# A change to a kernel

A Trainium2 kernel in raw Bass. Each change is traced through the code before it is run; then its result is given, and at the end why.

## The inputs

From the reference program:

~~~python
kernel_name = 'mk_seq_preln_d1_jaxref_r8_5037b3'
~~~

The reference program's inputs, by name, type and shape:

~~~text
L0_attn_x: float32 [8, 512, 128]
L0_attn_norm_w: float32 [128]
L0_attn_Wq: float32 [128, 128]
L0_attn_Wk: float32 [128, 128]
L0_attn_Wv: float32 [128, 128]
L0_attn_Wqf: float32 [8, 16]
L0_attn_Wkf: float32 [8, 16]
L0_attn_Wout: float32 [256, 128]
L0_ffn_gate_W: float32 [128, 8]
L0_ffn_mlp_W1: float32 [4, 128, 512]
L0_ffn_mlp_b1: float32 [4, 512]
L0_ffn_mlp_W2: float32 [4, 512, 128]
L0_ffn_mlp_b2: float32 [4, 128]
L0_ffn_kan_ln_g0: float32 [4, 128]
L0_ffn_kan_ln_b0: float32 [4, 128]
L0_ffn_kan_sl_W0: float32 [4, 1024, 256]
L0_ffn_kan_sl_b0: float32 [4, 256]
L0_ffn_kan_ln_g1: float32 [4, 256]
L0_ffn_kan_ln_b1: float32 [4, 256]
L0_ffn_kan_sl_W1: float32 [4, 2048, 128]
L0_ffn_kan_sl_b1: float32 [4, 128]
~~~

## The kernel

This version passes the check below. Parts that the changes do not touch are left out, as marked.

~~~python
from contextlib import ExitStack
import concourse.bass as bass
from concourse import mybir
ALU = mybir.AluOpType
ACT = mybir.ActivationFunctionType
AX = mybir.AxisListType
F32 = mybir.dt.float32
F16 = mybir.dt.float16
BF16 = mybir.dt.bfloat16
I32 = mybir.dt.int32
P = 128
B, T, D = 8, 512, 128
H, DH, FEAT = 16, 8, 16
NT = T // P
WIN = 64
WQ = P + WIN
# ... lines 17 to 21 left out
F, F2, G = 512, 256, 8
TS = 512
Q4 = TS // P
SIGS = 4
STEPS = (G, 2 * G)
MROWS = 4
# ... lines 28 to 34 stand in the diff
SHIFT_ROW = SPREAD * KR
FRONT = ["hT", "q", "k", "u", "v"]
RING_STEPS = FRONT + ["max", "lin", "win", "mT", "ytr", "ycT", "out", "h2T", "logit", "rank", "total"]
SPLIT = ["q", "k", "u"]
SLOTS = 3
# ... lines 40 to 44 left out
def batch_steps(u, tail, front):
    series = {"L": iter([("lin", n, j, u) for n in range(NHG) for j in range(6)]),
              "M": iter([("max", n, j, u) for n in range(NHG) for j in range(NT)]),
              "W": iter([("win", n, j, u) for n in range(NHG, 2 * NHG) for j in range(NT)]),
              "P": iter([("pv", n, 0, u) for n in range(2 * NHG)]),
              "Y": iter([("ytr", 0, 0, u)])}
    steps = [("begin", 0, 0, u)]
# ... lines 52 to 73 left out
JOBS, _ = numbered(PROGRAM, len(FRONT))
def transformer_kernel(nc, x, norm_w, Wq, Wk, Wv, Wqf, Wkf, Wout, gate_W, mW1, mb1, mW2, mb2,
                       g0, b0, kW0, kb0, g1, b1, kW1, kb1, grid, out):
    with ExitStack() as ctx:
        def sb(name, shape, dt=F32):
            return ctx.enter_context(nc.sbuf_tensor(name, shape, dt))
        def sem(name):
            return ctx.enter_context(nc.semaphore(name))
# ... lines 82 to 104 left out
        vaug = sb("vaug", [P, 2, NT, H // 2, 48])
# ... lines 106 to 120 left out
        y_sb = sb("y_sb", [P, 2, T])
# ... lines 122 to 149 left out
        KB, BIASES = E2 * (F2 + D) // P, E2 * (F2 + 2 * D) // P
# ... lines 151 to 153 left out
        kprm = sb("kprm", [P, RECS, 27])
        mprm = sb("mprm", [P, RECS, F // P])
        mbias = sb("mbias", [3, 2, D], BF16)
        grec = sb("grec", [P, 2, RECS, Q4, 2], I32)
        srec = sb("srec", [P, 2, RECS, Q4, 2], I32)
        zst = sb("zst", [P, Q4, 6])
        zmv = sb("zmv", [P, Q4, 2])
        zc = sb("zc", [P, 6, Q4])
        kconst = sb("kconst", [P, 3, Q4])
        space = [stack[u][m][:].bitcast(F32) for u in range(2) for m in range(3)]
# ... lines 164 to 170 stand in the diff
            "p (a q d) -> p a q d", a=MROWS, q=Q4)
        k_res, m_res = (space[5][:, 2048 * z + 1024:2048 * (z + 1)].rearrange("p (a q d) -> p a q d", a=2, q=Q4)
                        for z in range(2))
        zn = space[6][:, 0:Q4 * F2].rearrange("p (q f) -> p q f", q=Q4)
        mw = [space[6][:, 1024 * (1 + z):1024 * (2 + z)] for z in range(2)]
        mxs = space[6][:, 3072:3072 + TS]
        gelu = space[7][:, 0:F // P * TS].rearrange("p (r n) -> p r n", r=F // P)
        ring = ctx.enter_context(nc.psum_tensor("ring", [P, SLOTS, 2, 512], F32))
        pv = ctx.enter_context(nc.psum_tensor("pv", [P, 2, 512], F32))
        m_banks = [ring[:, SLOTS - 1, bk, :] for bk in range(2)]
        hl_d = nc.dram_tensor("hl_d", [3, 2, P, T], F16, kind="Internal").ap()
        h2_d = nc.dram_tensor("h2_d", [TOK + TS, D], F32, kind="Internal").ap()
        n2_d = nc.dram_tensor("n2_d", [TOK + TS, D], F32, kind="Internal").ap()
        acc_d = nc.dram_tensor("acc_d", [TOK + TS, D], F32, kind="Internal").ap()
        slot_d = nc.dram_tensor("slot_d", [E * TOK, 2], I32, kind="Internal").ap()
        kp_d = nc.dram_tensor("kp_d", [E2, P, 27], F32, kind="Internal").ap()
# ... lines 187 to 241 left out
        k_w0, k_w1, k_x, m_w1, m_w2 = ([sem(f"{name}_{u}") for u in range(2)] for name in (
            "k_w0", "k_w1", "k_x", "m_w1", "m_w2"))
        m_x = [sem(f"m_x_{u}") for u in range(MROWS)]
        k_grec, k_srec, m_grec, m_srec = ([sem(f"{name}_{u}") for u in range(RECS)] for name in (
            "k_grec", "k_srec", "m_grec", "m_srec"))
        k_xT, k_hT, k_st2, k_st, k_cf, k_zn, k_y, k_add, k_added = (
            sem(name) for name in ("k_xT", "k_hT", "k_st2", "k_st", "k_cf", "k_zn", "k_y", "k_add", "k_added"))
        k_sig, k_bas, k_mm = ([sem(f"{name}{z}") for z in range(2)] for name in ("k_sig", "k_bas", "k_mm"))
        m_xT, m_xs, m_h, m_g, m_mm, m_y, m_add, m_added = (
            sem(name) for name in ("m_xT", "m_xs", "m_h", "m_g", "m_mm", "m_y", "m_add", "m_added"))
        pool_at = sem("pool_at")
# ... lines 253 to 271 left out
        def batch_no(b, per, off):
            return b * per + off
        def load_counts(eng):
            eng.wait_ge(table_ready, 1)
            return [eng.value_load(n_i[0:1, kind:kind + 1], min_val=0, max_val=TILES) for kind in range(3)]
        LEAD, LEAD_DMA, SLOTS_LEAD = 1, 16, 128
        TILE_LEAD = 4
        def tile_no(k, per=1, part=None, back=0):
            return k * per + ((TILE_LEAD - back) * per + (per if part is None else part))
        def tile_lead(eng, *sems):
# ... lines 282 to 288 stand in the diff
        blk = ctx.enter_context(nc.Block())
        @blk.sync
        def _(sp):
            sp.sem_inc(mrow_loaded, LEAD_DMA)
            sp.sem_inc(rows_stored, LEAD_DMA)
            for u in range(2):
                sp.sem_inc(x1_stored[u], LEAD_DMA)
            sp.dma_start(xb[:], x_rows[0]).then_inc(x_loaded, 16)
            for k, w in enumerate((Wq, Wk, Wv)):
# ... lines 298 to 317 left out
            sp.dma_start(grid_sb[:], grid.unsqueeze(0).to_broadcast([P, G])).then_inc(kp_loaded, 16)
# ... lines 319 to 345 left out
            for s in range(3):
                sp.wait_ge(lo_ready, s + 1)
                for part, half in enumerate((hi, lo)):
                    sp.dma_start(hl_d[s, part], half[:, s, :]).then_inc(first_stored[s], 16)
# ... lines 350 to 352 left out
            sp.sem_inc(hl_stored, 32)
# ... lines 354 to 356 left out
            for rows in (h2_d, n2_d, acc_d):
                sp.dma_start(rows[TOK:].rearrange("(p t) d -> p (t d)", p=P), zero_rows).then_inc(pads_stored, 16)
            sp.wait_ge(kp_ready, 2)
            sp.dma_start(kp_d.rearrange("e p c -> p e c"), kp_all[:]).then_inc(pads_stored, 16)
            at = 0
            for rows in (kb0_d, kb1_d, mb_d):
                n = rows.shape[1] // P
                sp.dma_start(rows.rearrange("c (p x) -> p c x", p=P), bias3[:, :, at:at + n]).then_inc(pads_stored, 16)
# ... lines 365 to 395 left out
            n_kind = load_counts(sp)
            def tile_expert(kind, k):
# ... lines 398 to 404 stand in the diff
                done = ((m_grec, k_grec) if for_gather else (m_srec, k_srec))[kind][u % RECS]
                sp.wait_ge(last_use, tile_no(k, back=RECS))
                sp.dma_start((grec if for_gather else srec)[:, kind, u % RECS],
# ... lines 408 to 414 stand in the diff
                sp.dma_start(w[:, 0:F], mW1[e].rearrange("a p n -> (a p) n")).then_inc(m_w1[u % 2], 16)
# ... lines 416 to 444 stand in the diff
                with sp.If(n_kind[kind] > 0):
                    load_records(kind, 0, 0, True)
            with sp.If(n_kind[0] > 0):
                load_mlp(0, 0)
                load_records(0, 0, 0, False)
# ... lines 450 to 459 stand in the diff
                            load_records(1, i, u + 3, True)
                        with sp.If(k + 1 < n_kind[0]):
# ... lines 462 to 468 left out
            sp.dma_start(out.rearrange("b t d -> (b t) d"), acc_d[0:TOK]).then_inc(copied, 16)
            sp.wait_ge(copied, 16)
        @blk.gpsimd
        def _(pool):
# ... lines 473 to 507 left out
            def normed():
                pool.sem_inc(pool_at, 1)
# ... lines 510 to 512 left out
                last.then_inc(hn_ready, 1)
            def residual(u):
# ... lines 515 to 517 left out
                last.then_inc(xres_ready, 1)
# ... lines 519 to 548 left out
            def batches():
                for s, n, j, b in PROGRAM:
                    if s == "lin" and j < 2:
                        job = JOBS[(s, n, j, b)]
                        pool.wait_ge(freed[job % SLOTS], fill_no(job))
                        pool.sem_inc(pool_at, 1)
# ... lines 555 to 560 left out
                    if s == "residual":
                        pool.wait_ge(x1_stored[1 - b % 2], (b + 1) // 2 * 16 + LEAD_DMA)
                        pool.sem_inc(pool_at, 1)
                        residual(1 - b % 2)
                    if s == "coef2":
# ... lines 566 to 568 left out
                        pool.sem_inc(pool_at, 1)
                        for t in range(NT):
                            last = pool.tensor_scalar(n2[:, t, :], res[:, b % 2, t, :], c2[:, 2, t:t + 1],
                                                      c2[:, 3, t:t + 1], ALU.mult, ALU.add)
                        last.then_inc(n2_ready, 1)
                    if s == "scatter":
                        pool.wait_ge(rec_ready, batch_no(b, 1, 1))
                        pool.sem_inc(pool_at, 1)
                        for t in range(NT):
                            for c in range(2):
                                pool.indirect_dma_start(
                                    slot_d, bass.IndirectOffsetOnAxis(ap=pos[:, t, c:c + 1], axis=0),
# ... lines 581 to 587 left out
            tile_lead(pool, (m_added, 1), (k_added, 1), (k_cf, 6))
            def gather(kind, i, u):
                source, rec_sem, xT_sem, x_sem, dst = ((h2_d, m_grec, m_xT, m_x, m_rows),
# ... lines 591 to 615 stand in the diff
                        (zc[:, 1, :], half, ALU.pow), (zc[:, 2, :], kconst[:, 1, :], ALU.mult),
                        (zmv[:, :, 0], zc[:, 3, :], ALU.mult), (zc[:, 4, :], minus, ALU.mult))):
                    pool.tensor_tensor(zc[:, c, :], a, b_, op).then_inc(k_cf, 1)
                    if c < 5:
                        pool.wait_ge(k_cf, tile_no(k, 6, c + 1))
# ... lines 621 to 625 left out
            with pool.If(n_kind[1] > 0):
                hidden_coefficients(0, 0)
# ... lines 628 to 637 stand in the diff
                            scatter_add(0, i, u + 1)
                        with pool.If(k + 3 < n_kind[1]):
# ... lines 640 to 648 left out
            pool.sem_inc(all_added, 1)
        @blk.scalar
        def _(act):
            act.sem_inc(y_out[1], LEAD)
            act.wait_ge(prep_mm, 1)
            act.activation(w_T[:], slot(0)[:, 0, 0:D], ACT.Copy).then_inc(act_prep, 1)
            act.wait_ge(prep_mm, 2)
            act.activation(w_u[:], slot(1)[:, 0, 0:D], ACT.Copy).then_inc(act_prep, 1)
            def front(s, bf, u, job):
                wait_filled(act, job)
                src = slot(job)
                if s == "hT":
                    act.activation(hT[:], src[:, 0, :], ACT.Copy).then_inc(freed[job % SLOTS], 1)
                if s in SPLIT:
                    if s == "q" and bf > 0:
                        act.wait_ge(hl_stored, bf * 32)
                    act.activation(hi[:, SPLIT.index(s), :], src[:, 0, :], ACT.Copy).then_inc(hi_ready, 1)
# ... lines 666 to 674 left out
            last.then_inc(stack1_zeroed, 1)
            act.wait_ge(pads_stored, PAD_DMAS)
            act.wait_ge(slots_stored, SLOTS_LEAD)
            def batches():
                for s, n, j, b in PROGRAM:
# ... lines 680 to 682 left out
                    if s == "mT":
# ... lines 684 to 688 left out
                        act.sem_inc(freed[job % SLOTS], 1)
# ... lines 690 to 715 left out
                    if s == "pv" and n % 4 == 3:
                        act.wait_ge(pv_done, batch_no(b, 8, LEAD + n + 1))
                        act.activation(y_sb[:, 1, :], pv[:, 1, :], ACT.Copy
# ... lines 719 to 728 left out
                        act.activation(sc[:, 7, :], sc[:, 6, :], ACT.Exp).then_inc(exp_ready, 1)
            batches()
# ... lines 731 to 745 stand in the diff
                else:
                    act.wait_ge(k_hT, tile_no(k))
                for g in steps:
                    f = g // G
                    act.wait_ge(k_bas[z], tile_no(k, STEPS[z], g + 1 - SIGS))
                    prm = kprm[:, u % RECS]
                    if z == 0:
                        src, scale, bias = pv[:, 0, :], prm[:, 0:1], prm[:, 1 + g:2 + g]
                    else:
                        src, scale, bias = ring[:, 1, f, :], prm[:, 9 + f:10 + f], prm[:, 11 + g:12 + g]
                    act.activation(sig[z][:, g % SIGS, :], src, ACT.Sigmoid, bias=bias, scale=scale
                                   ).then_inc(k_sig[z], 1)
            with act.If(n_kind[0] > 0):
                hidden(0, 0)
# ... lines 760 to 777 stand in the diff
            def link(ins):
                count[0] += 1
                ins.then_inc(dve_chain, 1)
                dve.wait_ge(dve_chain, count[0])
            def norm_stats(bf):
                dve.wait_ge(x_loaded, bf * 16 + 16)
                return [dve.bn_stats(stats[:, t, :], xb[:, t, :]) for t in range(NT)][-1]
# ... lines 785 to 790 left out
            dve.sem_inc(y_out[0], LEAD)
# ... lines 792 to 801 left out
            dve.tensor_scalar(w_n[:, 3, :], w_raw[:, 0, :], nw[:], None, ALU.mult).then_inc(prep_dve, 1)
            dve.wait_ge(prep_mm, 1)
            dve.tensor_tensor(by_dim(m_blk[:]), by_head(slot(0)[:, 1, 0:P]), by_head(block[:]), ALU.mult).then_inc(prep_dve, 1)
            dve.wait_ge(zeroed, 1)
            for m in range(3):
                last = dve.tensor_copy(stack[0][m][:], stack[1][0][:])
            last.then_inc(stack0_zeroed, 1)
            def front(s, bf, u, job):
# ... lines 810 to 815 left out
                dve.sem_inc(freed[job % SLOTS], 1)
# ... lines 817 to 822 left out
            last.then_inc(ones_column, 1)
            dve.memset(pv[:], 0.0).then_inc(pv_zeroed, 1)
# ... lines 825 to 832 left out
            dve.tensor_scalar(pads[:, :, 0], pads[:, :, 0], float(TOK), None, ALU.add).then_inc(pads_ready, 1)
# ... lines 834 to 841 left out
            last.then_inc(kp_ready, 1)
# ... lines 843 to 989 left out
            for kind in range(2):
                last = dve.tensor_tensor(grid3[:, 0, kind], tile_idx[:, 0, kind].unsqueeze(1).to_broadcast(shape),
                                         tab_e[:, 5, kind, 0:E2 - 1].unsqueeze(2).to_broadcast(shape), ALU.is_ge)
            link(last)
            for row in range(2):
                for kind in range(2):
                    last = dve.tensor_tensor(grid3[:, 1 + row, kind], grid3[:, 0, kind],
# ... lines 997 to 999 left out
            for row in range(2):
                for kind in range(2):
                    last = dve.tensor_reduce(sums[:, row, kind], grid3[:, 1 + row, kind].rearrange("a j t -> a t j"),
                                             AX.X, ALU.add)
            link(last)
            dve.tensor_tensor(sums[:, 2], sums[:, 0], tile_idx[:, 1], ALU.add)
            link(dve.tensor_tensor(sums[:, 3], sums[:, 1], tile_idx4[:], ALU.add))
            for kind in range(2):
                dve.tensor_scalar(sums[:, 0, kind], sums[:, 2, kind], float((kind + 1) * E2 * TOK // TS - 1), None,
                                  ALU.min)
            link(dve.tensor_tensor(sums[:, 1], sums[:, 3], tab_e[:, 3, :, 0:1].to_broadcast([1, 2, ENTRIES]), ALU.add))
            dve.tensor_copy(tab_i[:, 0], sums[:, 0])
            link(dve.tensor_scalar(sums[:, 2], sums[:, 1], float(Q4), 0.0, ALU.min, ALU.max))
            dve.tensor_scalar(tab_i[:, 1], tab_i[:, 0], (TOK // TS).bit_length() - 1, None, ALU.logical_shift_right)
            dve.tensor_copy(tab_i[:, 2], sums[:, 2])
            dve.tensor_copy(n_i[:, 0:2].unsqueeze(2), tab_e[:, 5, :, E2 - 1:E2])
            link(dve.tensor_tensor(n_i[:, 2:3], tab_e[:, 5, 0, E2 - 1:E2], tab_e[:, 5, 1, E2 - 1:E2], ALU.max))
# ... lines 1017 to 1056 stand in the diff
                for q in range(Q4):
# ... lines 1058 to 1064 stand in the diff
                    last = dve.tensor_scalar(zn[:, q, :], z_rows(q), zc[:, 3, q:q + 1], zc[:, 5, q:q + 1],
                                             ALU.mult, ALU.add)
                last.then_inc(k_zn, 1)
# ... lines 1068 to 1074 stand in the diff
                weighted(0, 0, 0)
# ... lines 1076 to 1090 stand in the diff
                        with dve.If(k + 1 < n_kind[0]):
# ... lines 1092 to 1099 stand in the diff
            pe.sem_inc(pv_done, LEAD)
            pe.wait_ge(const_ready, 2)
            pe.wait_ge(prep_dve, 1)
# ... lines 1103 to 1107 left out
            pe.matmul(slot(1)[:, 0, 0:D], w_T[:], m_blk[:], start=True, stop=True).then_inc(prep_mm, 1)
            pe.wait_ge(act_prep, 2)
            def front(s, bf, job, hT_job):
# ... lines 1111 to 1115 left out
                dst = slot(job)
                if s == "hT":
                    for t in range(NT):
                        mm = pe.transpose(dst[:, 0, P * t:P * (t + 1)], hn[:, t, :], identf[:])
                if s in SPLIT:
                    w = {"q": w_n[:, 0, :], "k": w_n[:, 1, :], "u": w_u[:]}[s]
                    mm = pe.matmul(dst[:, 0, :], w, hT[:], start=True, stop=True)
                if s == "v":
                    for t in range(NT):
                        mm = pe.matmul(dst[:, 0, P * t:P * (t + 1)], hT[:, P * t:P * (t + 1)], w_n[:, 2, :],
                                       start=True, stop=True)
                mm.then_inc(filled[job % SLOTS], 1)
# ... lines 1128 to 1134 left out
            def batches():
                for s, n, j, b in PROGRAM:
# ... lines 1137 to 1142 left out
                    if s == "max":
# ... lines 1144 to 1154 left out
                        mm.then_inc(filled[job % SLOTS], 1)
                    if s == "mT":
# ... lines 1157 to 1162 left out
                        mm.then_inc(filled[job % SLOTS], 1)
                    if s == "lin" and j < 2:
# ... lines 1165 to 1172 left out
                        mm.then_inc(filled[job % SLOTS], 1)
# ... lines 1174 to 1199 left out
                    if s == "pv":
# ... lines 1201 to 1229 left out
                        mm.then_inc(pv_done, 1)
                    if s == "ytr":
# ... lines 1232 to 1238 left out
                        mm.then_inc(filled[job % SLOTS], 1)
                    if s == "ycT":
# ... lines 1241 to 1248 left out
                        mm.then_inc(filled[job % SLOTS], 1)
                    if s == "out":
# ... lines 1251 to 1254 left out
                        for t in range(NT):
                            for kind in range(2):
                                mm = pe.matmul(slot(job)[:, 0, P * t:P * (t + 1)], ycT[:, kind, P * t:P * (t + 1)],
                                               wout[:, kind, :], start=(kind == 0), stop=(kind == 1))
                        mm.then_inc(filled[job % SLOTS], 1)
                    if s == "h2T":
# ... lines 1261 to 1263 left out
                        for t in range(NT):
                            mm = pe.transpose(slot(job)[:, 0, P * t:P * (t + 1)], h2[:, t, :], identf[:])
                        mm.then_inc(filled[job % SLOTS], 1)
                    if s == "logit":
# ... lines 1268 to 1271 left out
                        for t in range(NT):
                            mm = pe.matmul(slot(job)[:, 0, 8 * t:8 * (t + 1)], h2T[:, P * t:P * (t + 1)], gate[:],
                                           start=True, stop=True)
                        mm.then_inc(filled[job % SLOTS], 1)
                    if s == "rank":
# ... lines 1277 to 1279 left out
                        for t in range(NT):
                            for t2 in range(t + 1):
                                mm = pe.matmul(slot(job)[:, 0, E * t:E * (t + 1)], upper[:] if t2 == t else ones_bf[:],
                                               sel[:, t2, :], start=(t2 == 0), stop=(t2 == t))
                        mm.then_inc(filled[job % SLOTS], 1)
                    if s == "total":
                        job = JOBS[(s, n, 0, b)]
                        wait_freed(pe, job)
                        for t in range(NT):
                            mm = pe.matmul(slot(job)[:, 0, 0:E], ones_bf[:], sel[:, t, :], start=(t == 0),
                                           stop=(t == NT - 1))
# ... lines 1291 to 1299 stand in the diff
                pe.wait_ge(*((m_g, tile_no(k, F // P, back=1)) if kind == 0 else (k_sig[0], tile_no(k, G, back=1))))
                for q in range(Q4):
                    mm = pe.transpose((m_banks[0], pv[:, 0, :])[kind][:, P * q:P * (q + 1)], rows[:, u % n, q, :], identf[:])
# ... lines 1303 to 1362 stand in the diff
                    for q in range(Q4):
# ... lines 1364 to 1383 stand in the diff
            with pe.If(n_kind[1] > 0):
                rows_transposed(1, 0, 0)
            with pe.If(n_kind[1] > 0):
                kan_first(0, 0)
            with pe.If(n_kind[1] > 1):
                rows_transposed(1, 0, 1)
            with pe.If(n_kind[0] > 0):
# ... lines 1391 to 1400 stand in the diff
                            hidden_transposed(i, u)
                        with pe.If(k + 2 < n_kind[1]):
# ... lines 1403 to 1424 left out
        args.append(nc.dram_tensor(name, a.shape, mybir.dt.from_np(a.dtype), kind="ExternalInput").ap())
# ... lines 1426 to 1430 left out
~~~

## The check

Each version is built for the chip and then run in the instruction-level simulator with its race detector on. The run must end, and the outputs must be finite and agree with the reference within bounds. A version can fail by a data race, a semaphore race, a deadlock, NaN or inf, wrong values, a read of memory that it has not written, or a refusal by the build. The simulator fills memory that was never written with NaN and refuses most reads of bytes that still belong to an earlier tile.

## Change 1, to the kernel above

~~~diff
--- before.py
+++ after.py
@@ -28,7 +28,10 @@
 RECS = 4
 TOK = B * T
 TILES = 20
-ENTRIES = TILES + 4
+UNROLL = 12
+TURNS = -(-TILES // UNROLL)
+ENTRIES = UNROLL * TURNS + 4
+FIRST_ROWS, LAST_ROWS = (3, 2, 0), (1,)
 GRID_LO, GRID_HI = -1.2, 0.2
 KR = 3 * DH
 SPREAD = 5
@@ -164,7 +167,11 @@
         space += [Pb[:, 0, 0:4096], Pb[:, 1, 0:4096]]
         kbias = [Pb[0:3, 0, 4096 + (F2 + D) // 2 * r:4096 + (F2 + D) // 2 * (r + 1)].bitcast(BF16) for r in range(RECS)]
         kw = [space[0], space[1]]
-        basis = [space[2 + z].rearrange("p (r n) -> p r n", r=G) for z in range(2)]
+        basis = [[space[2][:, TS * g:TS * (g + 1)] for g in range(G)],
+                 [space[3][:, TS * g:TS * (g + 1)] for g in range(G)]
+                 + [space[7][:, TS * (4 + g):TS * (5 + g)] for g in range(4)]
+                 + [vaug[:].rearrange("p u t a c -> p (u t a c)")[:, TS * (4 + g):TS * (5 + g)] for g in range(2)]
+                 + [y_sb[:, g, :] for g in range(2)]]
         sig = [space[4][:, 2048 * z:2048 * (z + 1)].rearrange("p (r n) -> p r n", r=SIGS) for z in range(2)]
         k_rows = space[5][:, 0:1024].rearrange("p (a q d) -> p a q d", a=2, q=Q4)
         m_rows = vaug[:].rearrange("p u t a c -> p (u t a c)")[:, 0:MROWS * Q4 * D].rearrange(
@@ -282,7 +289,7 @@
             for s_, per in sems:
                 eng.sem_inc(s_, TILE_LEAD * per)
         def use_no(buffers, i, u, per):
-            return i * (RECS // buffers * per) + (u // buffers + 1) * per
+            return i * (UNROLL // buffers * per) + (u // buffers + 1) * per
         W_DMAS = 6
         STACK_DMAS = 16 * 7
         PAD_DMAS = 16 * 7
@@ -398,7 +405,7 @@
                 e = sp.value_load(tab_i[0:1, 1, kind, bass.ds(k, 1)], min_val=kind * E2, max_val=kind * E2 + E2 - 1)
                 return bass.ds(e - kind * E2, 1)
             def load_records(kind, i, u, for_gather):
-                k = i * RECS + u
+                k = i * UNROLL + u
                 per = E2 * TOK // TS
                 at = sp.value_load(tab_i[0:1, 0, kind, bass.ds(k, 1)], min_val=kind * per, max_val=kind * per + per - 1)
                 last_use = ((m_xT, k_xT) if for_gather else (m_added, k_added))[kind]
@@ -408,7 +415,7 @@
                              slot_d.rearrange("(n q p) w -> n p q w", p=P, q=Q4)[bass.ds(at, 1)].rearrange(
                                  "a p q w -> (a p) q w")).then_inc(done, 16)
             def load_mlp(i, u):
-                k = i * RECS + u
+                k = i * UNROLL + u
                 w = mw[u % 2]
                 e = tile_expert(0, k)
                 sp.wait_ge(m_g, tile_no(k, F // P, back=2))
@@ -416,29 +423,29 @@
                 with nc.allow_non_contiguous_dma(reason="512 words"):
                     sp.dma_start(mprm[:, u % RECS], mb1[e].rearrange("a (f p) -> (a p) f", p=P)
                                  ).then_inc(m_w1[u % 2], 16)
-                sp.wait_ge(m_y, tile_no(k, back=2))
+                sp.wait_ge(m_y, tile_no(k, 2, back=2))
                 sp.dma_start(w[:, F:2 * F].rearrange("p (f n) -> p f n", f=F // P),
                              mW2[e].rearrange("a (f p) n -> (a p) f n", p=P)).then_inc(m_w2[u % 2], 16)
                 sp.dma_start(mbias[:, u % 2], mb_d.rearrange("c (e n) -> e c n", n=D)[e].rearrange(
                     "a c n -> (a c) n")).then_inc(m_w2[u % 2], 16)
             def load_first(i, u):
-                k = i * RECS + u
+                k = i * UNROLL + u
                 w = kw[u % 2]
                 load_records(1, i, u, False)
                 e = tile_expert(1, k)
                 sp.wait_ge(k_zn, tile_no(k, back=2))
                 sp.dma_start(w[:, 0:2048].rearrange("p (g n) -> p g n", g=G),
                              kW0[e].rearrange("a (p g) n -> (a p) g n", g=G)).then_inc(k_w0[u % 2], 16)
-                sp.dma_start(kprm[:, u], kp_d[e].rearrange("a p c -> (a p) c")).then_inc(k_w0[u % 2], 16)
+                sp.dma_start(kprm[:, u % RECS], kp_d[e].rearrange("a p c -> (a p) c")).then_inc(k_w0[u % 2], 16)
                 for rows, a_, n in ((kb0_d, 0, F2), (kb1_d, F2, D)):
-                    sp.dma_start(kbias[u][:, a_:a_ + n],
+                    sp.dma_start(kbias[u % RECS][:, a_:a_ + n],
                                  rows.rearrange("c (e n) -> e c n", n=n)[e].rearrange("a c n -> (a c) n")
                                  ).then_inc(k_w0[u % 2], 16)
             def load_second(i, u):
-                k = i * RECS + u
+                k = i * UNROLL + u
                 w = kw[u % 2]
                 e = tile_expert(1, k)
-                sp.wait_ge(k_y, tile_no(k, back=2))
+                sp.wait_ge(k_y, tile_no(k, 2, back=2))
                 sp.dma_start(w[:, 2048:4096].rearrange("p (f x) -> p f x", f=2),
                              kW1[e].rearrange("a (f p g) n -> (a p) f (g n)", f=2, g=G)).then_inc(k_w1[u % 2], 16)
             for kind in range(2):
@@ -450,10 +457,10 @@
             for kind, u in ((0, 1), (1, 1), (0, 2), (0, 3), (1, 2)):
                 with sp.If(n_kind[kind] > u):
                     load_records(kind, 0, u, True)
-            with sp.Fori(0, TILES // RECS) as i:
-                with sp.If(i * RECS < n_kind[2]):
-                    for u in range(RECS):
-                        k = i * RECS + u
+            with sp.Fori(0, TURNS) as i:
+                with sp.If(i * UNROLL < n_kind[2]):
+                    for u in range(UNROLL):
+                        k = i * UNROLL + u
                         with sp.If(k < n_kind[1]):
                             load_first(i, u)
                         with sp.If(k + 3 < n_kind[1]):
@@ -591,25 +598,27 @@
                                                        (n2_d, k_grec, k_xT, k_x, k_rows))[kind]
                 n = len(x_sem)
                 pool.wait_ge(rec_sem[u % RECS], use_no(RECS, i, u, 16))
-                pool.wait_ge(xT_sem, tile_no(i * RECS + u, back=n))
+                pool.wait_ge(xT_sem, tile_no(i * UNROLL + u, back=n))
                 pool.sem_inc(pool_at, 1)
                 for q in range(Q4):
                     pool.indirect_dma_start(dst[:, u % n, q, :], None, source, bass.IndirectOffsetOnAxis(
                         ap=grec[:, kind, u % RECS, q, 0:1], axis=0)).then_inc(x_sem[u % n], 16)
             def scatter_add(kind, i, u):
                 y_sem, add_sem, added, src = ((m_y, m_add, m_added, m_res), (k_y, k_add, k_added, k_res))[kind]
-                k = i * RECS + u
-                pool.wait_ge(y_sem, tile_no(k))
-                pool.sem_inc(pool_at, 1)
-                for q in range(Q4):
-                    pool.indirect_dma_start(acc_d, bass.IndirectOffsetOnAxis(ap=srec[:, kind, u % RECS, q, 0:1], axis=0),
-                                            src[:, u % 2, q, :], None, compute_op=ALU.add).then_inc(add_sem, 16)
+                k = i * UNROLL + u
+                for part, rows in enumerate((FIRST_ROWS, LAST_ROWS)):
+                    pool.wait_ge(y_sem, tile_no(k, 2, part + 1))
+                    pool.sem_inc(pool_at, 1)
+                    for q in rows:
+                        pool.indirect_dma_start(
+                            acc_d, bass.IndirectOffsetOnAxis(ap=srec[:, kind, u % RECS, q, 0:1], axis=0),
+                            src[:, u % 2, q, :], None, compute_op=ALU.add).then_inc(add_sem, 16)
             def end_of_add(kind, i, u):
                 add_sem, added = ((m_add, m_added), (k_add, k_added))[kind]
-                pool.wait_ge(add_sem, (i * RECS + u) * 64 + 64)
+                pool.wait_ge(add_sem, (i * UNROLL + u) * 64 + 64)
                 pool.sem_inc(added, 1)
             def hidden_coefficients(i, u):
-                k = i * RECS + u
+                k = i * UNROLL + u
                 pool.wait_ge(k_st, tile_no(k))
                 for c, (a, b_, op) in enumerate((
                         (zmv[:, :, 1], kconst[:, 0, :], ALU.mult), (zc[:, 0, :], kconst[:, 2, :], ALU.add),
@@ -628,10 +637,10 @@
             with pool.If(n_kind[0] > 0):
                 scatter_add(0, 0, 0)
                 end_of_add(0, 0, 0)
-            with pool.Fori(0, TILES // RECS) as i:
-                with pool.If(i * RECS < n_kind[2]):
-                    for u in range(RECS):
-                        k = i * RECS + u
+            with pool.Fori(0, TURNS) as i:
+                with pool.If(i * UNROLL < n_kind[2]):
+                    for u in range(UNROLL):
+                        k = i * UNROLL + u
                         with pool.If(k + 1 < n_kind[1]):
                             hidden_coefficients(i, u + 1)
                         with pool.If(k + 1 < n_kind[0]):
@@ -731,15 +740,15 @@
             n_kind = load_counts(act)
             tile_lead(act, (m_g, F // P), (k_sig[0], G), (k_sig[1], 2 * G))
             def hidden(i, u):
-                k = i * RECS + u
+                k = i * UNROLL + u
                 act.wait_ge(m_w1[u % 2], use_no(2, i, u, 32))
-                act.wait_ge(m_mm, tile_no(k, back=1))
+                act.wait_ge(m_mm, tile_no(k, 2, back=1))
                 for f in range(F // P):
                     act.wait_ge(m_h, tile_no(k, F // P, f + 1))
                     act.activation(gelu[:, f, :], m_banks[(f + 1) % 2], ACT.Gelu,
                                    bias=mprm[:, u % RECS, f:f + 1]).then_inc(m_g, 1)
             def sigmoids(z, i, u, steps):
-                k = i * RECS + u
+                k = i * UNROLL + u
                 if z == 0:
                     act.wait_ge(k_w0[u % 2], use_no(2, i, u, 64))
                     act.wait_ge(k_xT, tile_no(k))
@@ -760,18 +769,16 @@
             for u in range(2):
                 with act.If(n_kind[1] > u):
                     sigmoids(0, 0, u, range(G))
-            with act.Fori(0, TILES // RECS) as i:
-                with act.If(i * RECS < n_kind[2]):
-                    for u in range(RECS):
-                        k = i * RECS + u
+            with act.Fori(0, TURNS) as i:
+                with act.If(i * UNROLL < n_kind[2]):
+                    for u in range(UNROLL):
+                        k = i * UNROLL + u
                         with act.If(k + 1 < n_kind[0]):
                             hidden(i, u + 1)
                         with act.If(k < n_kind[1]):
-                            sigmoids(1, i, u, range(G))
+                            sigmoids(1, i, u, range(2 * G))
                         with act.If(k + 2 < n_kind[1]):
                             sigmoids(0, i, u + 2, range(G))
-                        with act.If(k < n_kind[1]):
-                            sigmoids(1, i, u, range(G, 2 * G))
         @blk.vector
         def _(dve):
             count = [0]
@@ -1017,40 +1024,43 @@
             dve.wait_ge(slots_stored, SLOTS_LEAD + 128 * B)
             dve.sem_inc(table_ready, 1)
             n_kind = load_counts(dve)
-            tile_lead(dve, (m_xs, 1), (m_y, 1), (k_y, 1), (k_st2, 1), (k_st, 1), (k_zn, 1), (k_bas[0], G),
+            tile_lead(dve, (m_xs, 1), (m_y, 2), (k_y, 2), (k_st2, 1), (k_st, 1), (k_zn, 1), (k_bas[0], G),
                       (k_bas[1], 2 * G))
             weight = srec[:].bitcast(F32)
             def copy_rows(i, u):
-                k = i * RECS + u
+                k = i * UNROLL + u
                 dve.wait_ge(m_xT, tile_no(k))
                 dve.wait_ge(m_h, tile_no(k, F // P, back=1))
                 dve.tensor_copy(mxs, m_banks[0]).then_inc(m_xs, 1)
             def weighted(kind, i, u):
-                k = i * RECS + u
-                rec_sem, added, mm_sem, per, dst, y_sem = (
-                    (m_srec, m_added, m_mm, 1, m_res, m_y), (k_srec, k_added, k_mm[1], 2 * G, k_res, k_y))[kind]
+                k = i * UNROLL + u
+                rec_sem, added, mm_sem, dst, y_sem, y = (
+                    (m_srec, m_added, m_mm, m_res, m_y, m_banks[1]),
+                    (k_srec, k_added, k_mm[1], k_res, k_y, pv[:, 1, :]))[kind]
                 dve.wait_ge(rec_sem[u % RECS], use_no(RECS, i, u, 16))
                 dve.wait_ge(added, tile_no(k, back=2))
-                dve.wait_ge(mm_sem, tile_no(k, per))
-                for q in range(Q4):
-                    last = dve.tensor_scalar(dst[:, u % 2, q, :], (m_banks[1], pv[:, 1, :])[kind][:, P * q:P * (q + 1)],
-                                             weight[:, kind, u % RECS, q, 1:2], (1.0, -4.0)[kind], ALU.mult, ALU.mult)
-                last.then_inc(y_sem, 1)
-            def basis_functions(z, i, u, steps):
-                k = i * RECS + u
-                for g in steps:
+                for part, rows in enumerate((FIRST_ROWS, LAST_ROWS)):
+                    dve.wait_ge(mm_sem, tile_no(k, 2, part + 1))
+                    for q in rows:
+                        last = dve.tensor_scalar(dst[:, u % 2, q, :], y[:, P * q:P * (q + 1)],
+                                                 weight[:, kind, u % RECS, q, 1:2], (1.0, -4.0)[kind], ALU.mult, ALU.mult)
+                    last.then_inc(y_sem, 1)
+            def basis_functions(z, i, u):
+                k = i * UNROLL + u
+                for g in range(STEPS[z]):
                     dve.wait_ge(k_sig[z], tile_no(k, STEPS[z], g + 1))
-                    dve.wait_ge(k_mm[z], tile_no(k, STEPS[z], g + 1 - G))
+                    if g == 0:
+                        dve.wait_ge(k_mm[z], tile_no(k, 2, back=1))
                     s_ = sig[z][:, g % SIGS, :]
-                    dve.scalar_tensor_tensor(basis[z][:, g % G, :], s_, -1.0, s_, ALU.add, ALU.mult
-                                             ).then_inc(k_bas[z], 1)
+                    dve.scalar_tensor_tensor(basis[z][g], s_, -1.0, s_, ALU.add, ALU.mult).then_inc(k_bas[z], 1)
             def z_rows(q):
                 return ring[:, 0, q // 2, F2 * (q % 2):F2 * (q % 2 + 1)]
             def hidden_stats(i, u):
-                k = i * RECS + u
-                dve.wait_ge(k_mm[0], tile_no(k, G))
-                for q in range(Q4):
-                    last = dve.bn_stats(zst[:, q, :], z_rows(q))
+                k = i * UNROLL + u
+                for part, rows in enumerate((FIRST_ROWS, LAST_ROWS)):
+                    dve.wait_ge(k_mm[0], tile_no(k, 2, part + 1))
+                    for q in rows:
+                        last = dve.bn_stats(zst[:, q, :], z_rows(q))
                 last.then_inc(k_st2, 1)
                 dve.wait_ge(k_st2, tile_no(k))
                 dve.tensor_copy(spacer[:], zst[:, 0, 0:1])
@@ -1058,7 +1068,7 @@
                     last = dve.bn_aggr(zmv[:, q, :], zst[:, q, :])
                 last.then_inc(k_st, 1)
             def hidden_norm(i, u):
-                k = i * RECS + u
+                k = i * UNROLL + u
                 dve.wait_ge(k_cf, tile_no(k, 6))
                 dve.wait_ge(k_hT, tile_no(k, back=1))
                 for q in range(Q4):
@@ -1068,7 +1078,7 @@
             with dve.If(n_kind[0] > 0):
                 copy_rows(0, 0)
             with dve.If(n_kind[1] > 0):
-                basis_functions(0, 0, 0, range(G))
+                basis_functions(0, 0, 0)
                 hidden_stats(0, 0)
                 hidden_norm(0, 0)
             with dve.If(n_kind[0] > 0):
@@ -1076,15 +1086,13 @@
             with dve.If(n_kind[0] > 1):
                 copy_rows(0, 1)
             with dve.If(n_kind[1] > 1):
-                basis_functions(0, 0, 1, range(G))
-            with dve.Fori(0, TILES // RECS) as i:
-                with dve.If(i * RECS < n_kind[2]):
-                    for u in range(RECS):
-                        k = i * RECS + u
+                basis_functions(0, 0, 1)
+            with dve.Fori(0, TURNS) as i:
+                with dve.If(i * UNROLL < n_kind[2]):
+                    for u in range(UNROLL):
+                        k = i * UNROLL + u
                         with dve.If(k < n_kind[1]):
-                            basis_functions(1, i, u, range(0, G))
-                        with dve.If(k + 2 < n_kind[1]):
-                            basis_functions(0, i, u + 2, range(G))
+                            basis_functions(1, i, u)
                         with dve.If(k + 1 < n_kind[1]):
                             hidden_stats(i, u + 1)
                             hidden_norm(i, u + 1)
@@ -1092,8 +1100,9 @@
                             weighted(0, i, u + 1)
                         with dve.If(k + 2 < n_kind[0]):
                             copy_rows(i, u + 2)
+                        with dve.If(k + 2 < n_kind[1]):
+                            basis_functions(0, i, u + 2)
                         with dve.If(k < n_kind[1]):
-                            basis_functions(1, i, u, range(G, 2 * G))
                             weighted(1, i, u)
         @blk.tensor
         def _(pe):
@@ -1291,9 +1300,9 @@
                         mm.then_inc(filled[job % SLOTS], 1)
             batches()
             n_kind = load_counts(pe)
-            tile_lead(pe, (m_xT, 1), (m_h, F // P), (m_mm, 1), (k_xT, 1), (k_hT, 1), (k_mm[0], G), (k_mm[1], 2 * G))
+            tile_lead(pe, (m_xT, 1), (m_h, F // P), (m_mm, 2), (k_xT, 1), (k_hT, 1), (k_mm[0], 2), (k_mm[1], 2))
             def rows_transposed(kind, i, u):
-                k = i * RECS + u
+                k = i * UNROLL + u
                 x_sem, rows, xT_sem = ((m_x, m_rows, m_xT), (k_x, k_rows, k_xT))[kind]
                 n = len(x_sem)
                 pe.wait_ge(x_sem[u % n], use_no(n, i, u, 64))
@@ -1303,60 +1312,57 @@
                 mm.then_inc(xT_sem, 1)
             def load_blocks(kind, k):
                 return pe.value_load(tab_i[0:1, 2, kind, bass.ds(k, 1)], min_val=0, max_val=Q4)
-            def for_blocks(blocks, products):
-                with pe.If(blocks < 3):
+            def for_blocks(blocks, products, done):
+                with pe.If(blocks > 3):
+                    products(3)
+                with pe.If(blocks > 2):
                     products(2)
-                with pe.If(blocks > 2):
-                    with pe.If(blocks < 4):
-                        products(3)
-                    with pe.If(blocks > 3):
-                        products(4)
+                for q in range(2):
+                    products(q).then_inc(done, 1)
             def bias_row(dst, copies, row, n):
                 pe.matmul(dst.rearrange("p (q d) -> p q d", q=copies), ones_bf[0:3, :],
                           row.unsqueeze(1).to_broadcast([3, copies, n]), start=True, stop=True)
             def mlp_first(i, u):
-                k = i * RECS + u
+                k = i * UNROLL + u
                 pe.wait_ge(m_w1[u % 2], use_no(2, i, u, 32))
                 pe.wait_ge(m_xs, tile_no(k))
-                pe.wait_ge(m_y, tile_no(k, back=1))
+                pe.wait_ge(m_y, tile_no(k, 2, back=1))
                 for f in range(F // P):
                     if f > 1:
                         pe.wait_ge(m_g, tile_no(k, F // P, f - 1))
                     pe.matmul(m_banks[(f + 1) % 2], mw[u % 2][:, P * f:P * (f + 1)], mxs,
                               start=True, stop=True).then_inc(m_h, 1)
             def mlp_second(i, u):
-                k = i * RECS + u
+                k = i * UNROLL + u
                 blocks = load_blocks(0, k)
                 pe.wait_ge(m_w2[u % 2], use_no(2, i, u, 32))
                 pe.wait_ge(m_g, tile_no(k, F // P, F // P - 1))
                 bias_row(m_banks[1], Q4, mbias[:, u % 2], D)
-                def products(n):
+                def products(q):
                     for f in range(F // P):
                         pe.wait_ge(m_g, tile_no(k, F // P, f + 1))
-                        for q in range(n):
-                            mm = pe.matmul(m_banks[1][:, P * q:P * (q + 1)], gelu[:, f, P * q:P * (q + 1)],
-                                           mw[u % 2][:, F + D * f:F + D * (f + 1)], start=False, stop=True,
-                                           skip_group_check=True)
-                    mm.then_inc(m_mm, 1)
-                for_blocks(blocks, products)
+                        mm = pe.matmul(m_banks[1][:, P * q:P * (q + 1)], gelu[:, f, P * q:P * (q + 1)],
+                                       mw[u % 2][:, F + D * f:F + D * (f + 1)], start=False, stop=True,
+                                       skip_group_check=True)
+                    return mm
+                for_blocks(blocks, products, m_mm)
             def kan_first(i, u):
-                k = i * RECS + u
+                k = i * UNROLL + u
                 blocks = load_blocks(1, k)
                 pe.wait_ge(k_w0[u % 2], use_no(2, i, u, 64))
                 pe.wait_ge(k_zn, tile_no(k, back=1))
                 for bk in range(2):
                     bias_row(ring[:, 0, bk, :], 2, kbias[u % RECS][:, 0:F2], F2)
-                def products(n):
+                def products(q):
                     for g in range(G):
                         pe.wait_ge(k_bas[0], tile_no(k, G, g + 1))
-                        for q in range(n):
-                            mm = pe.matmul(ring[:, 0, q // 2, F2 * (q % 2):F2 * (q % 2 + 1)],
-                                           basis[0][:, g, P * q:P * (q + 1)], kw[u % 2][:, F2 * g:F2 * (g + 1)],
-                                           start=False, stop=True, skip_group_check=True)
-                        mm.then_inc(k_mm[0], 1)
-                for_blocks(blocks, products)
+                        mm = pe.matmul(ring[:, 0, q // 2, F2 * (q % 2):F2 * (q % 2 + 1)],
+                                       basis[0][g][:, P * q:P * (q + 1)], kw[u % 2][:, F2 * g:F2 * (g + 1)],
+                                       start=False, stop=True, skip_group_check=True)
+                    return mm
+                for_blocks(blocks, products, k_mm[0])
             def hidden_transposed(i, u):
-                k = i * RECS + u
+                k = i * UNROLL + u
                 pe.wait_ge(k_zn, tile_no(k))
                 pe.wait_ge(k_sig[1], tile_no(k, 2 * G, back=1))
                 for f in range(2):
@@ -1364,20 +1370,19 @@
                         mm = pe.transpose(ring[:, 1, f, P * q:P * (q + 1)], zn[:, q, P * f:P * (f + 1)], identf[:])
                 mm.then_inc(k_hT, 1)
             def kan_second(i, u):
-                k = i * RECS + u
+                k = i * UNROLL + u
                 blocks = load_blocks(1, k)
                 pe.wait_ge(k_w1[u % 2], use_no(2, i, u, 16))
-                pe.wait_ge(k_y, tile_no(k, back=1))
+                pe.wait_ge(k_y, tile_no(k, 2, back=1))
                 bias_row(pv[:, 1, :], Q4, kbias[u % RECS][:, F2:], D)
-                def products(n):
+                def products(q):
                     for g in range(2 * G):
                         pe.wait_ge(k_bas[1], tile_no(k, 2 * G, g + 1))
-                        for q in range(n):
-                            mm = pe.matmul(pv[:, 1, P * q:P * (q + 1)], basis[1][:, g % G, P * q:P * (q + 1)],
-                                           kw[u % 2][:, 2048 + D * g:2048 + D * (g + 1)], start=False, stop=True,
-                                           skip_group_check=True)
-                        mm.then_inc(k_mm[1], 1)
-                for_blocks(blocks, products)
+                        mm = pe.matmul(pv[:, 1, P * q:P * (q + 1)], basis[1][g][:, P * q:P * (q + 1)],
+                                       kw[u % 2][:, 2048 + D * g:2048 + D * (g + 1)], start=False, stop=True,
+                                       skip_group_check=True)
+                    return mm
+                for_blocks(blocks, products, k_mm[1])
             with pe.If(n_kind[0] > 0):
                 rows_transposed(0, 0, 0)
                 mlp_first(0, 0)
@@ -1391,10 +1396,10 @@
                 mlp_second(0, 0)
             with pe.If(n_kind[0] > 1):
                 rows_transposed(0, 0, 1)
-            with pe.Fori(0, TILES // RECS) as i:
-                with pe.If(i * RECS < n_kind[2]):
-                    for u in range(RECS):
-                        k = i * RECS + u
+            with pe.Fori(0, TURNS) as i:
+                with pe.If(i * UNROLL < n_kind[2]):
+                    for u in range(UNROLL):
+                        k = i * UNROLL + u
                         with pe.If(k + 1 < n_kind[0]):
                             mlp_first(i, u + 1)
                         with pe.If(k < n_kind[1]):
~~~

### Trace

1. Hunks in order.
- Constants: `UNROLL=12`, `TURNS=2`, `ENTRIES=28`, `FIRST_ROWS=(3,2,0)`, `LAST_ROWS=(1,)`.
- `basis` becomes lists: 8 views in `space[2]`; 16 across `space[3]`, `space[7]`, `vaug` and `y_sb`.
- `use_no` and all `k` use `UNROLL`; `kprm` and `kbias` take `u % RECS`.
- sync: `m_y` and `k_y` waits take 2 per tile.
- gpsimd: `scatter_add` in two parts.
- scalar: `m_mm` 2 per tile; the two halves of `sigmoids(1)` merged.
- vector: leads of 2, `weighted` and `hidden_stats` in two parts, `basis_functions` waits on `k_mm` once per tile, loop reordered.
- tensor: leads of 2, `for_blocks` by row block, products q-outer.

2. Do the indices survive 12 trips? `k = i*12+u`. For RECS buffers, `use_no(4,0,11,16)` = 48, and `use_no(4,1,0,16)` = 48+16 = 64. With 2 buffers and 32 each: u=11 gives 192, then i=1, u=0 gives 224. The prefetch `u+3` at u=11 gives i=0, u=14: (3+1)*16 = 64, equal to i=1, u=2. Slots agree because 12 divides by 4 and by 2. The last k is 23, `ENTRIES` is 28, and the Ifs bound each k by its count. Consistent.

3. Does `tile_no` hold with per=2? For k=0: lead 4*2 = 8, part 1 gives 9, part 2 gives 10, back=1 gives 8. For k=1, back=1 gives 10, both increments of tile 0. `tile_lead` increments `m_y`, `k_y`, `m_mm`, `k_mm[0]` and `k_mm[1]` by 8. At k=19, part 2 asks 48, and 8+40 arrive. `for_blocks` increments on q=0 and q=1 outside every If, so always two per tile. `add_sem` still gets 3+1 DMAs of 16, so 64 per tile. Counts close.

4. Do the new basis views fit? `space[3]` is already cut into 8 rows of 512. `gelu` takes words 0 to 2047 of `space[7]`, and the new rows take 2048 to 4095. `vaug` has 2*4*8*48 = 3072 words; `m_rows` ends at 2048, and the new rows take 2048 to 3071. `y_sb` gives two rows of 512. The sum is 8+4+2+2 = 16, with no overlap against the printed views. The old readers of `vaug` and `y_sb` belong to the attention batches. DVE starts the experts after `dve.wait_ge(slots_stored, SLOTS_LEAD + 128 * B)`, reached only after all scatters, which follow the batch products. Some of those intermediate lines are left out; nothing printed opens a race.

5. Is a basis row overwritten early? At g=0 DVE waits `k_mm[z]` at `tile_no(k, 2, back=1)`. The second increment sits on the final q=1 matmul, and matmuls complete in program order by the Trainium skill's page on TensorE. All reads of the previous tile are then done. The 16 rows of z=1 need no mid-tile reuse. `sig` keeps its `k_bas` wait of `g+1-SIGS`. This closes.

6. Can the reordered queues wait in a ring? ACT issues hidden(u+1), sigmoids(1,u), sigmoids(0,u+2). DVE issues basis(1,u), stats and norm(u+1), weighted(0,u+1), copy(u+2), basis(0,u+2), weighted(1,u). hidden(u+1) needs mlp_first(u+1), whose `m_xs` came one turn before. basis(1,u) needs hidden_transposed(u), whose `k_zn` came before. Stats(u+1) need kan_first(u+1), whose basis came in the previous turn. kan_second(u) needs only basis(1,u), first in DVE's turn. sigmoids(0,u+2) stalls at g=4 until basis(0,u+2), and nothing ahead of that on DVE needs a later ACT item. The PE loop order is partly left out; no cycle shows in the printed lines.

7. Is `kprm[:, u % RECS]` reloaded too soon? `load_first(k)` waits `k_zn(k-2)`. On DVE that follows basis(1,k-3), which waited for `k_mm[1]` of k-4 and for sigmoids(1,k-3). Tile k-4 has finished with `kprm` and `kbias`. `load_second` waits both `k_y` steps of k-2, which protects `kw`.

8. Are the rows computed at the first increment? PE runs q=3 if blocks>3, q=2 if blocks>2, then q=0 with an increment, then q=1 with an increment. With blocks=4 the first increment covers 3, 2, 0; with blocks=2, rows 2 and 3 hold only the bias, written by `bias_row`. Data values are complete for `FIRST_ROWS`. `start=False` after a whole-bank `start=True` bias accumulates correctly.

9. What does PE do while DVE reads them? In `kan_second`, tile 0, after `k_mm[1]` = 9, PE goes straight on with `products(1)`: 16 matmuls into `pv[:, 1, 128:256]`. DVE, released by `dve.wait_ge(mm_sem, tile_no(k, 2, part + 1))` at 9, reads `pv[:, 1, 384:512]`, then 256:384 and 0:128. The bytes are disjoint. Does the bank differ? `pv` is [P, 2, 512] fp32, so `pv[:, 1, :]` is one 2 KiB bank, and all 128 partitions are used on both sides. Same bank, same quadrants, one engine writing and another reading.

10. Does any line order them? The q=1 matmuls wait only on `k_bas[1]`, already full by the q=0 pass. DVE waits only for the first increment. No wait puts the reads before or after the q=1 matmuls. The Trainium skill's PSUM page states that two engines on one bank and quadrant collide even at disjoint columns, raising `PSUM_COLLISION` with wrong reads, and that the guard must be per bank, not per address.

11. Is this the only place? In `weighted(0,...)`, `m_banks[1]` is read at rows 3, 2, 0 while PE writes row 1: four matmuls in the same bank. In `hidden_stats`, rows 3 and 2 lie in `ring[:, 0, 1]`, safe from q=1, but row 0 lies in `ring[:, 0, 0, 0:256]` while q=1 writes `ring[:, 0, 0, 256:512]`: eight matmuls, again unordered. Before the change, one increment after the last product separated PE from DVE in all three places, and that separation is removed.

12. Could DVE instead be late every time? At tile 0, `weighted(0,0,0)` may come late behind other DVE work. For `hidden_stats(0,0)`, DVE has finished `basis_functions(0,0,0)` and waits at the part-1 value, so rows 3, 2 and 0 start while PE still has eight 256-column matmuls to run. The overlap on row 0 is likely, and the missing order is certain.

13. Other operands: `tensor_scalar` and `bn_stats` each take one PSUM input, and the DMA sources stay in SBUF. Nothing illegal shows.

14. Weighing: counts, views and queue order close. The fault is same-bank PE writes and DVE reads with no order, probably met first in `hidden_stats`. The remaining doubt is whether the check judges PSUM by bank or only by bytes; by bytes alone the kernel would run correctly. The forecast is a PSUM bank conflict.

Verdict before the run: it fails with a data race (chance of passing: 42 in 100).

### Result

The version failed with a data race.

~~~text
PsumBankConflict: PSUM bank conflict (core 0): DVE READ(ring) and the earlier PE WRITE(ring) both use PSUM bank 0, partitions 0-31, and nothing orders them: the earlier instruction is PE instruction #4185 and engine DVE is only synchronized with PE instructions through #4177.
Prior Instruction I-18411 :  PE Matmult wait:S[k_bas0]>=40 out=[dt.float32@ring_set+256:[[3072, 128], [1, 256]]] in=[dt.float32@stack00_set+1792:[[4096, 128], [1, 256]], dt.float32@stack20_set+3712:[[4096, 128], [1, 128]]] start_tensor_calc=False stop_tensor_calc=True tile_size=(128, 128) tile_position=(0, 0)  update:S[k_mm0]++1
Current Instruction I-10636 : DVE BNStats out=[dt.float32@zst_set:[[24, 128], [1, 6]]] in=[dt.float32@ring_set:[[3072, 128], [1, 256]]] 
~~~

## Trying a fix

Steps 9 to 11 found it. PE #4185, the q=1 matmul at `ring_set+256`, shares bank 0 with DVE's row-0 `BNStats`; `k_mm0` orders only through #4177, eight earlier. Row 0 must await the second increment, as must every `weighted` row, all in one bank.

~~~diff
--- before.py
+++ after.py
@@ -1040,6 +1040,6 @@
                 dve.wait_ge(rec_sem[u % RECS], use_no(RECS, i, u, 16))
                 dve.wait_ge(added, tile_no(k, back=2))
-                for part, rows in enumerate((FIRST_ROWS, LAST_ROWS)):
-                    dve.wait_ge(mm_sem, tile_no(k, 2, part + 1))
+                dve.wait_ge(mm_sem, tile_no(k, 2))
+                for rows in (FIRST_ROWS, LAST_ROWS):
                     for q in rows:
                         last = dve.tensor_scalar(dst[:, u % 2, q, :], y[:, P * q:P * (q + 1)],
@@ -1058,5 +1058,5 @@
             def hidden_stats(i, u):
                 k = i * UNROLL + u
-                for part, rows in enumerate((FIRST_ROWS, LAST_ROWS)):
+                for part, rows in enumerate(((3, 2), (0, 1))):
                     dve.wait_ge(k_mm[0], tile_no(k, 2, part + 1))
                     for q in rows:
~~~

After the first `k_mm[0]` increment PE writes only bank 0 of slot 0, while DVE reads rows 3 and 2 in bank 1. `weighted` starts after both increments, yet still raises `y_sem` twice, so the split scatter keeps its counts. No wait asks for a value that was not already needed, and the q=1 products wait for no `y_sem` step of their tile, so no new deadlock arises. The run stopped at tile 0, so the later turns and the new views in `vaug` and `y_sb` may hide a second fault. Chance of passing: 83 in 100.

The patched version passed the check.

The pass confirms that the patched version meets the check; it was not run on a chip. The patch cures the fault: rows 3 and 2 of `hidden_stats` may still be read during the q=1 products, from the other bank, and row 0 waits. `weighted` gives up its overlap with those products but keeps its two `y_sem` steps. The failing run named only bank 0 of `ring`, which `weighted` does not read, so no run tested the `weighted` hunk alone. No further place to mend shows in the printed lines.

## Why change 1 failed

The Trainium skill's PSUM page gives the rule: a TensorE write and a VectorE read must be ordered per bank and quadrant, even when their columns are disjoint. In the first kernel `hidden_stats` waited for `tile_no(k, G)`, met only after the last g's last product, and `weighted` likewise waited for the full count of its products.

A run on a chip could go wrong too: the same page gives `PSUM_COLLISION`, status 1004 and mostly wrong reads for a TensorE write overlapping a VectorE read in one bank and quadrant.

The trace in hindsight. The forecast was right. Step 11 decided it, with steps 9 and 10 supplying the mechanism. Step 6 is too narrow where it says that `kan_second(u)` "needs only basis(1,u)": it also waits on `k_w1`, whose load waits for `k_y` of two tiles back, and on `k_y` of the tile before. Neither needs a later item of DVE's queue, so its conclusion stands as far as the printed lines show. Step 13 is too wide where it says that "the DMA sources stay in SBUF": that holds for the scatter-adds, while the gathers and the weight loads read DRAM. None reads PSUM, so its conclusion stands too.

The recounts agree: 9 and 10 for tile 0, 48 at k=19, 192 then 224 in step 2, and eight q=1 matmuls in `kan_first` beside `hidden_stats`. The result settles step 14's doubt: for a PE write and a DVE read in PSUM the check judges by bank and quadrant, not bytes.

Step 4 (old readers of `vaug` and `y_sb`) and step 6 (PE loop order) rested partly on left-out lines. Step 12's "likely" overlap was a timing guess, needed for nothing. Step 11's other two places, `m_banks[1]` and `pv[:, 1, :]`, are not named by the message; the patched version orders both by waiting for `tile_no(k, 2)` before any row in `weighted`.

To carry over. When a change moves a semaphore increment earlier so that VectorE may read some PSUM columns sooner, list the TensorE writes that still follow the increment and check that each one into the same bank and quadrant is ordered before or after the read, even at disjoint columns.
